# A change to a kernel

A Trainium2 kernel in raw Bass. Each change is traced through the code before it is run; then its result is given, and at the end why.

## The inputs

From the reference program:

~~~python
kernel_name = 'mk_hybrid_d1_jaxref_r4_18c4ee'
~~~

The reference program's inputs, by name, type and shape:

~~~text
L0_attn_a_x: float32 [16, 512, 256]
L0_attn_a_Wq: float32 [256, 256]
L0_attn_a_Wk: float32 [256, 256]
L0_attn_a_Wv: float32 [256, 256]
L0_attn_a_Wo: float32 [256, 256]
L0_attn_b_Wq: float32 [256, 256]
L0_attn_b_bq: float32 [256]
L0_attn_b_Wk: float32 [256, 256]
L0_attn_b_bk: float32 [256]
L0_attn_b_Wv: float32 [256, 256]
L0_attn_b_bv: float32 [256]
L0_attn_b_Wf: float32 [16, 256]
L0_attn_b_bf: float32 [16]
L0_attn_b_Wo: float32 [256, 256]
L0_attn_b_bo: float32 [256]
L0_ffn_router_w: float32 [64, 256]
L0_ffn_w_gate: float32 [64, 256, 192]
L0_ffn_w_up: float32 [64, 256, 192]
L0_ffn_w_down: float32 [64, 192, 256]
L0_ffn_ws_gate_up: float32 [256, 384]
L0_ffn_ws_down: float32 [192, 256]
~~~

## The kernel

This version passes the check below. Parts that the changes do not touch are left out, as marked.

~~~python
import math
import numpy as np
def wait(eng, sem, value):
    if not isinstance(value, int) or value > 0:
        eng.wait_ge(sem, value)
def passed_by(eng, passed):
    eng.sem_inc(passed, 1)
def walk(eng, total, trip, look_back, stages):
    deepest = max(lag for lag, _ in stages)
    lead = trip * -(-(deepest + look_back) // trip)
    def step(s, k, peeled):
        for lag, stage in stages:
            if not peeled or 0 <= s - lag < total:
                stage(s - lag, (k - lag) % trip)
    for s in range(lead):
        step(s, s % trip, True)
    with eng.Fori(lead // trip, total // trip) as i:
        for k in range(trip):
            step(i * trip + k, k, False)
    for s in range(total, total + deepest):
        step(s, s % trip, True)
def turns(n, k, trip):
    return n // trip if isinstance(n, int) else (n - k) // trip
Q_PARTS = (0, 0, 1, 1, 0, 2)
K_PARTS = (0, 1, 0, 1, 2, 0)
MAX_SLOTS = 3
LAYERS = 2
EDGE = 64
def operands(parts, q, k, b, f, slots):
    for tile, parts_of, half in ((q, Q_PARTS, 0), (k, K_PARTS, 2)):
        for slot in slots:
            src = parts[b, 4 * parts_of[slot] + half + f].rearrange("(g e d) t -> e d g t", e=2, d=16)
# ... lines 33 to 38 stand in the diff
    import concourse.bass as bass
# ... lines 40 to 46 stand in the diff
    SEQS = 16
    TILES = SEQS * TPB
    HALF = DK // 2
    with ExitStack() as ctx:
        def sb(name, shape, dt=fp32):
            return ctx.enter_context(nc.sbuf_tensor("a1_" + name, shape, dt))
        def pb(name, shape, dt=fp32):
            return ctx.enter_context(nc.psum_tensor("a1_" + name, shape, dt))
        def sem(name):
            return nc.alloc_semaphore("a1_" + name)
        w_rows = sb("w_rows", [P, 6, D])
        w_qk = sb("w_qk", [P, 2, 2 * D])
        w_v = sb("w_v", [P, 2, D])
        ident = const["ident_sb"]
# ... lines 61 to 69 left out
        shift = sb("shift", [P, TPB, 1])
        xn = sb("xn", [P, TPB, D])
        xnT = sb("xnT", [P, 2, 2, P])
        rot_cos = sb("rot_cos", [P, 2, 2 * D])
        rot_sin = sb("rot_sin", [P, 2, 2 * D])
        qk = sb("qk", [P, 2, 2 * D])
        v = sb("v", [P, 2, TPB, D])
        rest = sb("rest", [P, 2, 2 * D])
# ... lines 78 to 85 stand in the diff
        stats_done, mv_done, ve_done, rstd_done, xn_done = (sem(n) for n in ("stats_done", "mv_done", "ve_done", "rstd_done", "xn_done"))
        x_turned, xnT_done, qk_projected, v_projected, v_copied = (sem(n) for n in ("x_turned", "xnT_done", "qk_projected", "v_projected", "v_copied"))
# ... lines 88 to 94 stand in the diff
        def _(sp):
            sp.dma_start(ident[:], const["ident"]).then_inc(ident_in, 16)
            for i, w in enumerate((wq, wk, wv)):
                sp.dma_start(w_rows[:, 2 * i:2 * i + 2, :], w.rearrange("(c p) d -> p c d", p=P)).then_inc(w_in[i], 16)
            def load(n, k):
                j, u = k % TPB, k % 2
                wait(sp, xn_done, n - TRIP + 1)
# ... lines 102 to 105 left out
            def store_v(n, k):
                if k % TPB == TPB - 1:
                    sp.wait_ge(v_copied, n + 1)
                    first = (n - TPB + 1) * P
                    sp.dma_start(dram["v"][bass.ds(first, S), :].rearrange("(t p) d -> p t d", p=P), v[:, k // TPB]).then_inc(v_stored[k // TPB], 16)
            def store_parts(n, k):
                if k % TPB == TPB - 1:
                    sp.wait_ge(high_done, n + 1)
                    sp.wait_ge(mid_done, n + 1)
                    sp.wait_ge(low_done, n + 1)
                    sp.dma_start(dram["parts"][turns(n, k % TPB, TPB)].rearrange("g p t -> p g t"),
# ... lines 117 to 127 stand in the diff
        def _(pool):
# ... lines 129 to 134 stand in the diff
                nc.gpsimd.tensor_tensor(var_eps[:, u], mean_var[:, j, 1:2], eps[:], ALU.add).then_inc(ve_done, 1)
                pool.wait_ge(ve_done, n + 1)
                nc.gpsimd.tensor_tensor(rstd[:, j], var_eps[:, u], minus_half[:], ALU.pow).then_inc(rstd_done, 1)
            def split(n, k):
                j, u = k % TPB, k % 2
                pool.wait_ge(mid_done, n + 1)
                nc.gpsimd.tensor_tensor(parts[:, k // TPB, 2, :, j * P:(j + 1) * P], rest[:, u, :].rearrange("p (g t) -> p g t", g=4), parts[:, k // TPB, 1, :, j * P:(j + 1) * P],
                                        ALU.subtract).then_inc(low_done, 1)
            def rotated(n, k):
                j, u = k % TPB, k % 2
# ... lines 145 to 153 stand in the diff
                nc.vector.bn_stats(stats[:, u, :], xt[:, k, :]).then_inc(stats_done, 1)
                dve.wait_ge(stats_done, n + 1)
                wait(dve, xn_done, n - 3)
                passed_by(dve, dve_passed)
                nc.vector.bn_aggr(mean_var[:, j, :], stats[:, u, :]).then_inc(mv_done, 1)
            def centre(n, k):
# ... lines 160 to 162 left out
                nc.vector.tensor_scalar(shift[:, j], mean_var[:, j, 0:1], rstd[:, j], -1.0, ALU.mult, ALU.mult).then_inc(shift_done, 1)
            def rotate(n, k):
# ... lines 165 to 178 left out
            def remainder(n, k):
                j, u = k % TPB, k % 2
                dve.wait_ge(high_done, n + 1)
# ... lines 182 to 188 stand in the diff
                act.wait_ge(w_turned, i + 1)
                dst = w_qk[:, :, i * P:(i + 1) * P] if i < 4 else w_v[:, :, (i - 4) * P:(i - 3) * P]
                nc.scalar.activation(dst, ps_t[i % 2][:, 0:2, :], ACT.Copy).then_inc(w_copied, 1)
            def normalise(n, k):
# ... lines 193 to 195 left out
                nc.scalar.activation(xn[:, j, :], xt[:, k, :], ACT.Identity, bias=shift[:, j], scale=rstd[:, j]).then_inc(xn_done, 1)
            def evacuate_x(n, k):
# ... lines 198 to 200 left out
                nc.scalar.activation(xnT[:, u], ps_x[:], ACT.Copy).then_inc(xnT_done, 1)
                if isinstance(n, int) and n < len(ahead) / 2:
                    for held, source in ahead[2 * n:2 * n + 2]:
                        act.dma_start(held, source).then_inc(ahead_loaded, 16)
            def evacuate_v(n, k):
                j, u = k % TPB, k % 2
# ... lines 207 to 213 stand in the diff
                if j == 0:
                    wait(act, parts_stored[k // TPB], 16 * turns(n, k, TRIP))
                nc.scalar.activation(parts[:, k // TPB, 0, :, j * P:(j + 1) * P], ps_t[u][:], ACT.Copy).then_inc(high_done, 1)
            def middle(n, k):
                j, u = k % TPB, k % 2
                act.wait_ge(rest_done, n + 1)
                nc.scalar.activation(parts[:, k // TPB, 1, :, j * P:(j + 1) * P], rest[:, u, :].rearrange("p (g t) -> p g t", g=4), ACT.Copy).then_inc(mid_done, 1)
            walk(act, TILES, TRIP, TRIP, [(1, normalise), (7, middle), (2, evacuate_x), (3, evacuate_v), (5, high)])
            act.wait_ge(ahead_loaded, 16 * len(ahead))
        @block.tensor
        def _(pe):
# ... lines 225 to 233 left out
            def turn_x(n, k):
# ... lines 235 to 240 left out
            def project(n, k):
                j, u = k % TPB, k % 2
                pe.wait_ge(xnT_done, n + 1)
                wait(pe, rot_done, n - 1)
# ... lines 245 to 253 stand in the diff
                pe.wait_ge(qk_done, n + 1)
                wait(pe, rest_done, n - 1)
# ... lines 256 to 262 stand in the diff
    from contextlib import ExitStack
    fp32, bf16 = mybir.dt.float32, mybir.dt.bfloat16
    ALU, ACT, AX = mybir.AluOpType, mybir.ActivationFunctionType, mybir.AxisListType
    P, D, H, DK, S = 128, 256, 16, 16, 512
    SEQS, QT = 16, S // P
    PAIRS = H // 2
    PERIOD = 2 * PAIRS
    TOTAL = SEQS * PAIRS
    HALF = H // 2
    VW = 2 * DK
    PART_ROWS = MAX_SLOTS * DK
# ... lines 274 to 284 stand in the diff
    M_RING, S_RING = 3, 4
# ... lines 286 to 292 stand in the diff
            return ctx.enter_context(nc.sbuf_tensor("a2_" + name, shape, dt))
        def pb(name, shape, dt=fp32):
            return ctx.enter_context(nc.psum_tensor("a2_" + name, shape, dt))
# ... lines 296 to 312 stand in the diff
        att = sb("att", [P, 2, QT, D])
        attT = sb("attT", [P, 2, 4, P])
        xo = sb("xo", [P, 2, 2, D])
# ... lines 316 to 331 stand in the diff
        class Pair:
            def __init__(self, base, k):
                self.base, self.k = base, k
# ... lines 335 to 339 left out
        def turn_of(table, per_period, name, step):
            if isinstance(step.base, int):
                return table.get((name, PERIOD * step.base + step.k), -1)
            first = table[name, PERIOD + step.k]
# ... lines 344 to 347 left out
        def s_turn(name, step):
            return turn_of(S_AT, S_PERIOD, name, step)
        def m_bank(name, step):
            s = step.k if not isinstance(step.base, int) else PERIOD * step.base + step.k
            return ps_m[M_AT[name, s if isinstance(step.base, int) else PERIOD + s] % M_RING]
# ... lines 353 to 358 stand in the diff
                for lag, stage in stages:
                    if peeled and not 0 <= PERIOD * base + k - lag < TOTAL:
                        continue
                    stage(Pair(base, k - lag), Pair(base, k))
# ... lines 363 to 371 left out
        def _(sp):
            def load_qk(b, u, f, slots, loaded):
                for to, source in operands(dram["parts"], qs[u], ks[u], b, f, slots):
                    sp.dma_start(to, source).then_inc(loaded[u][f], 16)
            def scores_read(seq, f):
                wait(sp, s_filled, s_turn("score7", seq.ahead(4 * f + 3 + L_S)) + 1)
            def load_m(seq, u, f):
                wait(sp, m_drained, m_turn("shift", seq.ahead(4 * f + 3 + L_TURN)) + 1)
                for r in range(2):
                    row, at = PART_ROWS + r, r * 4
# ... lines 382 to 414 stand in the diff
                for u in range(2):
                    sequence(Pair(i, u * PAIRS), 2 * i + u, u, False)
            for b in (SEQS - 2, SEQS - 1):
# ... lines 418 to 420 left out
            sp.dma_start(const["ahead_x"][:].rearrange("p (t d) -> p t d", d=D), x_rows(x_out, 0)).then_inc(const["ahead_loaded"], 16)
        @block.gpsimd
# ... lines 423 to 434 stand in the diff
            for u in range(2):
# ... lines 436 to 442 stand in the diff
                passed_by(pool, pool_passed)
                nc.gpsimd.tensor_copy(high[:], row_max[:, group % 2]).then_inc(high_set, 1)
                pool.wait_ge(high_set, quarter(n))
                passed_by(pool, pool_passed)
                nc.gpsimd.tensor_copy(high_low[:, :, :, 0, :], high[:]).then_inc(high_wide, 1)
# ... lines 448 to 454 stand in the diff
                passed_by(pool, pool_passed)
                for r in range(2):
                    row, at = EDGE + PART_ROWS + r, HALF + r * 4
                    pool.dma_start(qs[n.u][row:row + 1, f * 4:(f + 1) * 4, 1, :], m_parts[at:at + 4, f, :]).then_inc(m_odd_loaded[f], 16)
            def spread(n, step):
                if n.p != 0:
                    return
                pool.wait_ge(v_loaded, eighth(n, 16))
                wait(pool, pv_done, n.count(2, -2 * PAIRS))
                passed_by(pool, pool_passed)
# ... lines 465 to 470 stand in the diff
                return n.base * (PERIOD // PAIRS * per) + (n.k // PAIRS + 1) * per
            def store(q):
                def stage(n, step):
# ... lines 474 to 476 left out
                    row = n.base * (2 * S) + (n.k // PAIRS) * S + q * 2 * P
                    pool.dma_start(x_out[bass.ds(row, 2 * P), :].rearrange("(t p) d -> p t d", p=P), xo[:, q]).then_inc(stored[q], 16)
                return stage
            walk_pairs(pool, [(L_TURN, split), (L_TURN, load_odd), (L_S, spread), (L_OUT[0] + 1, store(0)), (L_OUT[1] + 1, store(1))])
        @block.tensor
# ... lines 482 to 492 stand in the diff
                    wait(pe, m_drained, m_turn(names[1], step) + 1 - M_RING)
                    for e in range(2):
                        rows = slice(EDGE * e, EDGE * e + PART_ROWS)
                        nc.tensor.matmul(m_bank(names[e], step)[:], qs[u][rows, n.p, 0, t * P:(t + 1) * P], ks[u][rows, n.p, 0, :],
# ... lines 497 to 503 stand in the diff
                bank = m_bank("shift", step)
                for t in range(QT):
                    last = nc.tensor.transpose(bank[0:2 * HALF, t * P:(t + 1) * P], high_low[:, t].rearrange("p e r g -> p (e r g)"), ident[:])
                last.then_inc(m_filled, 1)
            def scores(t):
                def stage(n, step):
                    u = n.u
# ... lines 511 to 518 stand in the diff
                    wait(pe, s_drained, s_turn(names[1], step) + 1 - S_RING)
                    for layer, shift_rows in ((0, 0), (1, 2)):
                        for e in range(2):
                            rows = slice(EDGE * e, EDGE * e + PART_ROWS + shift_rows)
# ... lines 523 to 527 left out
            def mix_values(second):
                def stage(n, step):
                    t = 2 * (n.k % 2) + second
                    group = n.k // 2
                    if t == 0:
# ... lines 533 to 538 stand in the diff
                        last = nc.tensor.matmul(ps_o[VW * j:VW * (j + 1), :], va[n.u][:, t, (h0 + j) * VW:(h0 + j + 1) * VW],
                                                probs[:, group % 2, j, t, :], start=t == 0, stop=t == QT - 1)
                    last.then_inc(pv_done, 1)
                return stage
            def turn_output(n, step):
# ... lines 544 to 546 left out
                pe.wait_ge(o_copied, n.base * (PERIOD // 2) + group + 1)
# ... lines 548 to 552 left out
            def turn_att(q):
                def stage(n, step):
# ... lines 555 to 559 left out
                    for t in range(2):
                        for c in range(2):
                            at = (2 * t + c) * P
# ... lines 563 to 565 left out
            def project(q):
# ... lines 567 to 577 left out
            walk_pairs(pe, [(0, max_products(0)), (L_S, scores(0)), (L_S, scores(1)), (0, max_products(1)),
                            (L_OTURN, turn_output), (L_MIX + 1, mix_values(1)), (L_TURN, turn_shift),
                            (0, max_products(2)), (L_S, scores(2)), (L_S, scores(3)), (0, max_products(3)),
                            (L_ATT[0], turn_att(0)), (L_ATT[1], turn_att(1)), (L_OUT[0], project(0)), (L_OUT[1], project(1)), (L_MIX, mix_values(0))])
        @block.vector
# ... lines 583 to 595 stand in the diff
                wait(dve, m_even_loaded[f], n.base * 64 + n.k // PAIRS * 32)
                wait(dve, m_odd_loaded[f], n.base * 64 + n.k // PAIRS * 32)
                nc.vector.tensor_copy(m_parts[:, f, :], m_bank("shift", step)[0:2 * HALF, :]).then_inc(m_drained, 1)
# ... lines 599 to 610 left out
            def residual(q):
                def stage(n, step):
# ... lines 613 to 615 left out
                    if q == 0:
                        dve.wait_ge(xr_loaded[n.u], n.base * 16 + n.k // PERIOD * 16 + 16)
                    wait(dve, stored[q], n.base * 32 + n.k // PAIRS * 16)
# ... lines 619 to 621 left out
            walk_pairs(dve, [(0, maxima(0)), (0, maxima(1)), (L_OTURN, normalise), (L_TURN, copy_shift), (0, maxima(2)), (0, maxima(3)),
                             (L_OUT[0], residual(0)), (L_OUT[1], residual(1))], unrolled=2)
# ... lines 624 to 637 stand in the diff
                    if j == 0:
                        wait(act, pv_done, n.count(2, t + 1 - 2 * QT))
                    name = f"score{i}"
                    act.wait_ge(s_filled, s_turn(name, step) + 1)
                    nc.scalar.activation(probs[:, group % 2, j, t, :], s_bank(name, step)[:], ACT.Exp, scale=DK ** -0.5).then_inc(s_drained, 1)
# ... lines 643 to 659 left out
def moe_front(nc, tag, dram, x_in, x_out, const):
# ... lines 661 to 663 left out
    ALU, ACT, AX = mybir.AluOpType, mybir.ActivationFunctionType, mybir.AxisListType
    P, D, T, E, SF, CAP = 128, 256, 8192, 64, 192, 128
    SR = SF - P
    TILES, TPR = T // P, 4
    ROUNDS, S = TILES // TPR, TPR * P
    XB, RB = 3, 4
    OWN, EARLY_BUFFERS, KEPT_BUFFERS = 4, 4, 4
# ... lines 671 to 676 left out
    EARLY = ROUNDS // 2
    COUNTED = ROUNDS + L_GATE
    ASSIGN = [COUNTED + k // 2 for k in range(GROUPS)]
# ... lines 680 to 682 left out
    with ExitStack() as ctx:
        def sb(name, shape, dt=fp32):
            return ctx.enter_context(nc.sbuf_tensor(f"{tag}f_" + name, shape, dt))
        def pb(name, shape, dt=fp32):
            return ctx.enter_context(nc.psum_tensor(f"{tag}f_" + name, shape, dt))
        def sem(name):
            return nc.alloc_semaphore(f"{tag}f_" + name)
        w_gu, w_d = const["ws_gate_up_sb"], const["ws_down_sb"]
        ident, rw_rows, spare_row = const["ident_sb"], const["rw_rows"], const["spare_row_sb"]
# ... lines 692 to 700 left out
        early, at = const["early"], 0
# ... lines 702 to 716 left out
        row = in_early("k t d", [RB, TPR, D + E])
# ... lines 718 to 723 left out
        total = sb("total", [P, 2, TPR, 1])
# ... lines 725 to 742 left out
        setup, w_turned, w_copied, pad_stored = (sem(n) for n in ("setup", "w_turned", "w_copied", "pad_stored"))
# ... lines 744 to 1076 left out
def moe_experts(nc, tag, dram, x_out, const):
# ... lines 1078 to 1081 left out
    ALU, ACT, AX = mybir.AluOpType, mybir.ActivationFunctionType, mybir.AxisListType
    P, D, T, E, F = 128, 256, 8192, 64, 192
    PAIRS, C = E // 2, 2
    CD = 2 * F // P
    HALF = P // 2
    DK, H, VF, TERMS, FAR, NO_EXP = 16, 16, 256 + 16, 3, -1e30, -1e4
# ... lines 1088 to 1091 left out
        def sb(name, shape, dt=fp32):
            return ctx.enter_context(nc.sbuf_tensor(f"{tag}e_" + name, shape, dt))
        def pb(name, shape, dt=fp32):
            return ctx.enter_context(nc.psum_tensor(f"{tag}e_" + name, shape, dt))
        def sem(name):
            return nc.alloc_semaphore(f"{tag}e_" + name)
        ident, spare_row = const["ident_sb"], const["spare_row_sb"]
# ... lines 1099 to 1126 left out
        (masks_done, w_turned, w_copied) = (sem(n) for n in ("masks_done", "w_turned", "w_copied"))
# ... lines 1128 to 1345 left out
def forget_attention(nc, x_in, x_out, const):
# ... lines 1347 to 1350 left out
    ALU, ACT, AX = mybir.AluOpType, mybir.ActivationFunctionType, mybir.AxisListType
    P, D, H, DK, B = 128, 256, 16, 16, 8
    STEPS, COLS, GROUPS = 16, 8, 64
    SG = 4
    VB = 12
    VW = 2 * DK
    VF = D + H
    ROWS, HALVES, PAIR = 4, 2, 2
# ... lines 1359 to 1363 left out
    with ExitStack() as ctx:
        def sb(name, shape, dt=fp32):
            return ctx.enter_context(nc.sbuf_tensor("b_" + name, shape, dt))
        def pb(name, shape, dt=fp32):
            return ctx.enter_context(nc.psum_tensor("b_" + name, shape, dt))
        def sem(name):
            return nc.alloc_semaphore("b_" + name)
# ... lines 1371 to 1373 left out
        ident = const["ident_sb"]
# ... lines 1375 to 1387 left out
        xnT = sb("xnT", [P, 2, 2, SG * P])
# ... lines 1389 to 1407 left out
        ps_s = [pb(f"ps_s{u}", [P, HALVES, PAIR * P]) for u in range(ROWS)]
        ps_o = pb("ps_o", [P, 4, P])
# ... lines 1410 to 1678 left out
def held_constants(nc, ctx, a):
    from concourse import mybir
    fp32 = mybir.dt.float32
    P, D, E, SF, STEPS = 128, 256, 64, 192, 16
    held, ahead = {}, []
    def hold(name, shape):
        held[name] = ctx.enter_context(nc.sbuf_tensor("held_" + name, shape, fp32))
        return held[name]
    def rows(w):
# ... lines 1688 to 1692 left out
    source = a["L0_ffn_ws_gate_up"].rearrange("(c p) (h f) -> p c h f", p=P, h=2)
# ... lines 1694 to 1709 left out
    for name, parts in (("b_vf", "vf"), ("b_o", "o")):
        tile, at = hold(name, [P, sum(a["L0_attn_b_b" + m].shape[0] for m in parts)]), 0
# ... lines 1712 to 1718 left out
    for name, n in (("b_first_rows", P), ("b_terms", D + STEPS + D)):
        held[name] = ctx.enter_context(nc.sbuf_tensor("held_" + name, [P, n], mybir.dt.bfloat16))
# ... lines 1721 to 1723 left out
def program(nc, a):
# ... lines 1725 to 1727 left out
    P, D, T, E, SEQS, S = 128, 256, 8192, 64, 16, 512
    SPARE, F = P, 192
    OWN, EARLY, KEPT = 4, 4, 4
    GU, WD, DOWN = 2 * 2 * 2 * F, 2 * 2 * D, 2 * F // P * D
    def scratch(name, shape, dt=fp32):
        return nc.dram_tensor(name, shape, dt).ap()
    split = {"parts": scratch("parts", (SEQS, 12, P, S), bf16), "v": scratch("v", (T, D))}
# ... lines 1735 to 1738 left out
    def mixture(tag, x_in, x_out, x_stored):
        with (nc.sbuf_tensor(tag + "_slots", [P, E], u32) as slots, nc.sbuf_tensor(tag + "_slots_f", [P, E], fp32) as slots_f,
              nc.sbuf_tensor(tag + "_own", [P, OWN * (GU + WD) - WD], fp32) as own, nc.sbuf_tensor(tag + "_early", [P, EARLY * (GU + WD)], fp32) as early,
              nc.sbuf_tensor(tag + "_kept", [P, KEPT * (GU + WD)], fp32) as kept):
            buffers = []
            for memory, n in ((own, OWN), (early, EARLY), (kept, KEPT)):
                for k in range(n):
                    at = k * (GU + WD) - (WD if memory is own and k > 0 else 0)
# ... lines 1747 to 1752 left out
            with nc.cleanup_on_exit():
                moe_experts(nc, tag, routed, x_out, const)
# ... lines 1755 to 1767 stand in the diff
                attention_mix(nc, split, x0, x1, attention)
        mixture("m1", x1, x2, [(landed, 16 * SEQS) for landed in landing["x1_stored"]])
# ... lines 1770 to 1775 left out
def constants():
    P, S, DK, T = 128, 512, 16, 8192
# ... lines 1778 to 1780 left out
    item = np.arange(T // P)
# ... lines 1782 to 1812 left out
~~~

## The check

Each version is built for the chip and then run in the instruction-level simulator with its race detector on. The run must end, and the outputs must be finite and agree with the reference within bounds. A version can fail by a data race, a semaphore race, a deadlock, NaN or inf, wrong values, a read of memory that it has not written, or a refusal by the build. The simulator fills memory that was never written with NaN and refuses most reads of bytes that still belong to an earlier tile. The race detector takes semaphore waits and drains, with what follows from them, as order. Queue order serves between TensorE's matmuls and transposes, except in the row-tile case below; on another engine it does not order a compute instruction's write after an earlier compute instruction's read, whatever the distance. It also counts as data races, when nothing orders them, two engines on one PSUM bank and 32-partition quadrant, reads included; two matmuls from different row tiles of one tiling mode into one bank and quadrant; and two Pool instructions in which different Q7 cores both read or both write the same 16 partitions, the cores being counted from each operand's start partition. A wait on an engine's compute instruction covers its earlier compute instructions. Most reads of SBUF or PSUM bytes last written under another tensor's name are refused, padding included.

## Change 1, to the kernel above

~~~diff
--- before.py
+++ after.py
@@ -33,6 +33,15 @@
             for e in range(2):
                 row = EDGE * e + slot % MAX_SLOTS * 16
                 yield tile[row:row + 16, f * 4:(f + 1) * 4, slot // MAX_SLOTS, :], src[e]
+EARLY_PAIRS = 5
+EARLY_AT, TAIL_AT = 24, 66
+SHIFT_AT = EARLY_AT + 16
+def early_item(s):
+    if EARLY_AT <= s < EARLY_AT + 16:
+        return s - EARLY_AT
+    if TAIL_AT <= s < TAIL_AT + 4 * (EARLY_PAIRS - 4):
+        return 16 + s - TAIL_AT
+    return None
 def first_operands(parts, q, k, b, f):
     return operands(parts, q, k, b, f, range(MAX_SLOTS))
 def attention_project(nc, dram, x_in, wq, wk, wv, const, ahead):
@@ -40,7 +49,7 @@
     from concourse import mybir
     from contextlib import ExitStack
     fp32, bf16 = mybir.dt.float32, mybir.dt.bfloat16
-    ALU, ACT = mybir.AluOpType, mybir.ActivationFunctionType
+    ALU, ACT, AX = mybir.AluOpType, mybir.ActivationFunctionType, mybir.AxisListType
     P, D, H, DK = 128, 256, 16, 16
     TPB, TRIP = 4, 8
     S = TPB * P
@@ -78,8 +87,12 @@
         parts = const["second"][:, 0:2 * 3 * 4 * S].rearrange("p (u k g t) -> p u k g t", u=2, k=3, g=4)
         ps_x = pb("ps_x", [P, 2, P])
         ps_qk = [pb(f"ps_qk{u}", [P, 2 * D]) for u in range(2)]
-        ps_v = [pb(f"ps_v{u}", [P, D]) for u in range(2)]
+        ps_v = pb("ps_v", [P, D])
         ps_t = [pb(f"ps_t{u}", [P, 4, P]) for u in range(2)]
+        ps_e = [pb(f"ps_e{e}", [P, S]) for e in range(2)]
+        first_qs, first_ks = const["first_qs"], const["first_ks"]
+        row_max, high_max, high_low, m_parts = (const[n] for n in ("row_max", "high_max", "high_low", "m_parts"))
+        PART_ROWS, FILL_ROW, HEADS = MAX_SLOTS * DK, 32, H // 2
         ident_in, rope_in, w_in = sem("ident_in"), sem("rope_in"), [sem(f"w_in{i}") for i in range(3)]
         w_turned, w_copied, setup = sem("w_turned"), sem("w_copied"), sem("setup")
         x_loaded = [sem(f"x_loaded{k}") for k in range(TRIP)]
@@ -88,7 +101,9 @@
         rot_done, qk_done, qk_turned, high_done, rest_done, mid_done, low_done = (sem(n) for n in (
             "rot_done", "qk_done", "qk_turned", "high_done", "rest_done", "mid_done", "low_done"))
         v_stored, parts_stored = [sem(f"v_stored{u}") for u in range(2)], const["parts_stored"]
-        dve_passed, ahead_loaded, first_in = sem("dve_passed"), sem("ahead_loaded"), sem("first_in")
+        dve_passed, ahead_loaded, first_in = sem("dve_passed"), sem("ahead_loaded"), [sem(f"first_in{f}") for f in range(2)]
+        rows_set, early_filled, early_drained, pool_passed = (sem(n) for n in ("rows_set", "early_filled", "early_drained", "pool_passed"))
+        high_set, high_wide, low_set = (const[n] for n in ("high_set", "high_wide", "low_set"))
         shift_done = sem("shift_done")
         block = ctx.enter_context(nc.Block(no_gpsimd_drain=True))
         @block.sync
@@ -117,11 +132,26 @@
                                  parts[:, k // TPB].rearrange("p k g t -> p (k g) t")).then_inc(parts_stored[k // TPB], 16)
             def load_first(n, k):
                 if isinstance(n, int) and n in (5, 7):
+                    f = n // 2 - 2
                     sp.wait_ge(parts_stored[0], 16)
-                    for to, source in first_operands(dram["parts"], const["first_qs"], const["first_ks"], 0, n // 2 - 2):
-                        sp.dma_start(to, source).then_inc(first_in, 16)
-            walk(sp, TILES, TRIP, TRIP, [(0, load), (11, store_v), (14, store_parts), (14, load_first)])
-            sp.wait_ge(first_in, 16 * 24)
+                    for to, source in first_operands(dram["parts"], first_qs, first_ks, 0, f):
+                        sp.dma_start(to, source).then_inc(first_in[f], 16)
+                if isinstance(n, int) and n in (17, 19):
+                    f = n // 2 - 8
+                    sp.wait_ge(rows_set, 2)
+                    for to, source in operands(dram["parts"], first_qs, first_ks, 0, f, range(MAX_SLOTS, len(Q_PARTS))):
+                        sp.dma_start(to, source).then_inc(const["first_rest"][f], 16)
+            def load_shift(n, k):
+                if isinstance(n, int) and n == SHIFT_AT + 1:
+                    sp.wait_ge(early_drained, 33)
+                    for r in range(2):
+                        row, at = PART_ROWS + r, r * 4
+                        sp.dma_start(first_qs[row:row + 1, 0:4, 1, :], m_parts[at:at + 4, 0, :]).then_inc(const["m_even_loaded"][0], 16)
+            walk(sp, TILES, TRIP, 7 * TRIP - 14, [(0, load), (11, store_v), (14, store_parts), (14, load_first), (14, load_shift)])
+            for f in range(2):
+                sp.wait_ge(first_in[f], 16 * 12)
+                sp.wait_ge(const["first_rest"][f], 16 * 12)
+            sp.wait_ge(const["m_even_loaded"][0], 32)
             for s in range(2):
                 sp.wait_ge(v_stored[s], 16 * SEQS // 2)
         @block.gpsimd
@@ -129,6 +159,8 @@
             nc.gpsimd.memset(minus_half[:], -0.5).then_inc(setup, 1)
             nc.gpsimd.memset(eps[:], 1e-5).then_inc(setup, 1)
             pool.wait_ge(setup, 2)
+            nc.gpsimd.memset(first_ks[EDGE + FILL_ROW:2 * EDGE, :, 1, :], -1.0).then_inc(rows_set, 1)
+            pool.wait_ge(rows_set, 2)
             def inverse_deviation(n, k):
                 j, u = k % TPB, k % 2
                 pool.wait_ge(mv_done, n + 1)
@@ -145,9 +177,28 @@
                 pool.wait_ge(rot_done, n + 1)
                 wait(pool, qk_turned, n - 1)
                 nc.gpsimd.tensor_tensor(qk[:, u, :], rot_cos[:, u, :], rot_sin[:, u, :], ALU.add).then_inc(qk_done, 1)
-            walk(pool, TILES, TRIP, TRIP, [(0, inverse_deviation), (4, rotated), (7, split)])
+            def split_maxima(n, k):
+                if isinstance(n, int) and n == SHIFT_AT - 4:
+                    pool.wait_ge(early_drained, 32)
+                    passed_by(pool, pool_passed)
+                    nc.gpsimd.tensor_copy(high_max[:], row_max[:, 0]).then_inc(high_set, 1)
+                    pool.wait_ge(high_set, 1)
+                    passed_by(pool, pool_passed)
+                    nc.gpsimd.tensor_copy(high_low[:, :, :, 0, :], high_max[:]).then_inc(high_wide, 1)
+                    pool.wait_ge(high_wide, 1)
+                    nc.gpsimd.tensor_tensor(high_low[:, :, :, 1, :], row_max[:, 0], high_low[:, :, :, 0, :], ALU.subtract).then_inc(low_set, 1)
+            def load_shift(n, k):
+                if isinstance(n, int) and n == SHIFT_AT:
+                    pool.wait_ge(early_drained, 33)
+                    passed_by(pool, pool_passed)
+                    for r in range(2):
+                        row, at = EDGE + PART_ROWS + r, HEADS + r * 4
+                        pool.dma_start(first_qs[row:row + 1, 0:4, 1, :], m_parts[at:at + 4, 0, :]).then_inc(const["m_odd_loaded"][0], 16)
+            walk(pool, TILES, TRIP, 6 * TRIP - 7, [(0, inverse_deviation), (4, rotated), (7, split), (5, split_maxima), (7, load_shift)])
+            pool.wait_ge(const["m_odd_loaded"][0], 32)
         @block.vector
         def _(dve):
+            nc.vector.memset(first_ks[FILL_ROW:EDGE, :, 1, :], -1.0).then_inc(rows_set, 1)
             def statistics(n, k):
                 j, u = k % TPB, k % 2
                 dve.wait_ge(x_loaded[k], 16 * (turns(n, k, TRIP) + 1))
@@ -182,7 +233,18 @@
                 wait(dve, low_done, n - 1)
                 nc.vector.tensor_tensor(rest[:, u, :].rearrange("p (g t) -> p g t", g=4), ps_t[u][:], parts[:, k // TPB, 0, :, j * P:(j + 1) * P],
                                         ALU.subtract).then_inc(rest_done, 1)
-            walk(dve, TILES, TRIP, TRIP, [(0, statistics), (4, rotate), (6, remainder), (1, centre)])
+            def early_maxima(n, k):
+                item = early_item(n + 9) if isinstance(n, int) else None
+                if item is not None:
+                    p, t = divmod(item, 4)
+                    for e in range(2):
+                        dve.wait_ge(early_filled, 2 * item + e + 1 + (item >= 16))
+                        nc.vector.tensor_reduce(row_max[:, p // 4, t, e, p % 4:p % 4 + 1], ps_e[e][:], AX.X, ALU.max).then_inc(early_drained, 1)
+            def copy_shift(n, k):
+                if isinstance(n, int) and n == SHIFT_AT - 7:
+                    dve.wait_ge(early_filled, 33)
+                    nc.vector.tensor_copy(m_parts[:, 0, :], ps_e[0][0:2 * HEADS, :]).then_inc(early_drained, 1)
+            walk(dve, TILES, TRIP, 6 * TRIP - 9, [(0, statistics), (4, rotate), (6, remainder), (1, centre), (9, early_maxima), (9, copy_shift)])
         @block.scalar
         def _(act):
             for i in range(6):
@@ -207,7 +269,7 @@
                 act.wait_ge(v_projected, n + 1)
                 if j == 0:
                     wait(act, v_stored[k // TPB], 16 * turns(n, k, TRIP))
-                nc.scalar.activation(v[:, k // TPB, j, :], ps_v[u][:], ACT.Copy).then_inc(v_copied, 1)
+                nc.scalar.activation(v[:, k // TPB, j, :], ps_v[:], ACT.Copy).then_inc(v_copied, 1)
             def high(n, k):
                 j, u = k % TPB, k % 2
                 act.wait_ge(qk_turned, n + 1)
@@ -245,9 +307,9 @@
                 for c in range(2):
                     last = nc.tensor.matmul(ps_qk[u][:], xnT[:, u, c, :], w_qk[:, c, :], start=c == 0, stop=c == 1)
                 last.then_inc(qk_projected, 1)
-                wait(pe, v_copied, n - 1)
+                wait(pe, v_copied, n)
                 for c in range(2):
-                    last = nc.tensor.matmul(ps_v[u][:], xnT[:, u, c, :], w_v[:, c, :], start=c == 0, stop=c == 1)
+                    last = nc.tensor.matmul(ps_v[:], xnT[:, u, c, :], w_v[:, c, :], start=c == 0, stop=c == 1)
                 last.then_inc(v_projected, 1)
             def turn_qk(n, k):
                 j, u = k % TPB, k % 2
@@ -256,7 +318,24 @@
                 for g in range(4):
                     last = nc.tensor.transpose(ps_t[u][:, g, :], qk[:, u, g * P:(g + 1) * P], ident[:])
                 last.then_inc(qk_turned, 1)
-            walk(pe, TILES, TRIP, TRIP, [(2, turn_x), (3, project), (5, turn_qk)])
+            def early_products(n, k):
+                item = early_item(n + 9) if isinstance(n, int) else None
+                if item is not None:
+                    p, t = divmod(item, 4)
+                    if t == 0:
+                        pe.wait_ge(first_in[p // 4], 16 * 12)
+                    wait(pe, early_drained, 2 * item + (item >= 16))
+                    for e in range(2):
+                        rows = slice(EDGE * e, EDGE * e + PART_ROWS)
+                        nc.tensor.matmul(ps_e[e][:], first_qs[rows, p, 0, t * P:(t + 1) * P], first_ks[rows, p, 0, :],
+                                         start=True, stop=True).then_inc(early_filled, 1)
+            def turn_shift(n, k):
+                if isinstance(n, int) and n == SHIFT_AT - 8:
+                    pe.wait_ge(low_set, 1)
+                    for t in range(TPB):
+                        last = nc.tensor.transpose(ps_e[0][0:2 * HEADS, t * P:(t + 1) * P], high_low[:, t].rearrange("p e r g -> p (e r g)"), ident[:])
+                    last.then_inc(early_filled, 1)
+            walk(pe, TILES, TRIP, 6 * TRIP - 9, [(2, turn_x), (3, project), (5, turn_qk), (9, early_products), (9, turn_shift)])
 def attention_mix(nc, dram, x_in, x_out, const):
     import concourse.bass as bass
     from concourse import mybir
@@ -274,11 +353,11 @@
     FILL_ROW = 32
     L_TURN, L_S, L_MIX, L_OCOPY, L_OTURN = 1, 5, 7, 8, 10
     L_ATT, L_OUT, L_STORE = (10, 12), (11, 13), 14
-    def turns_in_order(order, total):
+    def turns_in_order(order, total, done):
         at, n = {}, 0
         for s in range(total):
             for name, lag, every, phase in order:
-                if 0 <= s - lag < TOTAL and (s - lag) % every == phase:
+                if 0 <= s - lag < TOTAL and (s - lag) % every == phase and s - lag >= done.get(name, 0):
                     at[name, s] = n
                     n += 1
         return at
@@ -286,7 +365,8 @@
     M_ORDER = ([(f"max{i}", 0, 1, 0) for i in range(4)] + [("output", L_OTURN, 2, 1), ("shift", L_TURN, 4, 3)]
                + [(f"max{i}", 0, 1, 0) for i in range(4, 8)] + [(f"out{q}", L_OUT[q], PAIRS, PAIRS - 1) for q in range(2)])
     S_ORDER = [(f"score{i}", L_S, 1, 0) for i in range(8)] + [(f"att{q}", L_ATT[q], PAIRS, PAIRS - 1) for q in range(2)]
-    M_AT, S_AT = turns_in_order(M_ORDER, TOTAL + 16), turns_in_order(S_ORDER, TOTAL + 16)
+    EARLY_DONE = dict({f"max{i}": EARLY_PAIRS for i in range(8)}, shift=4)
+    M_AT, S_AT = turns_in_order(M_ORDER, TOTAL + 16, EARLY_DONE), turns_in_order(S_ORDER, TOTAL + 16, {})
     M_PERIOD, S_PERIOD = 2 * (8 * PAIRS + 2 + PAIRS // 2 + 2), 2 * (8 * PAIRS + 2)
     with ExitStack() as ctx:
         def sb(name, shape, dt=fp32):
@@ -296,17 +376,13 @@
         def sem(name):
             return nc.alloc_semaphore("a2_" + name)
         woT = sb("woT", [P, 2, D])
-        fill = sb("fill", [P, 1])
         ident, wo_rows = const["ident_sb"], const["wo_rows"]
         qs = [const["first_qs"], const["second"][:, 0:H * S].rearrange("p (g l t) -> p g l t", g=PAIRS, l=LAYERS)]
         ks = [const["first_ks"], const["second"][:, H * S:].rearrange("p (g l t) -> p g l t", g=PAIRS, l=LAYERS)]
         vs = sb("vs", [P, QT, D])
         va = [sb(f"va{u}", [P, QT, H * VW]) for u in range(2)]
         xr = [sb(f"xr{u}", [P, QT, D]) for u in range(2)]
-        row_max = sb("row_max", [P, 2, QT, 2, 4])
-        high = sb("high", [P, QT, 2, 4], bf16)
-        high_low = sb("high_low", [P, QT, 2, 2, 4])
-        m_parts = sb("m_parts", [2 * HALF, 2, S], bf16)
+        row_max, high, high_low, m_parts = (const[n] for n in ("row_max", "high_max", "high_low", "m_parts"))
         probs = sb("probs", [P, 2, 4, QT, S])
         o_sb = sb("o_sb", [P, 2, S])
         rden = sb("rden", [P, 2, QT, 4])
@@ -316,16 +392,16 @@
         ps_m = [pb(f"ps_m{u}", [P, S]) for u in range(M_RING)]
         ps_s = [pb(f"ps_s{u}", [P, S]) for u in range(S_RING)]
         ps_o = pb("ps_o", [P, S])
-        w_turned, w_copied, fill_set = sem("w_turned"), sem("w_copied"), sem("fill_set")
-        rows_set = [sem(f"rows_set{u}") for u in range(2)]
+        w_turned, w_copied = sem("w_turned"), sem("w_copied")
+        rows_set = sem("rows_set")
         va_zeroed, va_ones = sem("va_zeroed"), sem("va_ones")
         first_loaded = [[sem(f"first_loaded{u}{f}") for f in range(2)] for u in range(2)]
-        rest_loaded = [[sem(f"rest_loaded{u}{f}") for f in range(2)] for u in range(2)]
+        rest_loaded = [const["first_rest"], [sem(f"rest_loaded1{f}") for f in range(2)]]
         v_loaded, va_done, pool_passed = sem("v_loaded"), sem("va_done"), sem("pool_passed")
         xr_loaded = [sem(f"xr_loaded{u}") for u in range(2)]
-        m_even_loaded, m_odd_loaded = ([sem(f"m_{e}_loaded{f}") for f in range(2)] for e in ("even", "odd"))
+        m_even_loaded, m_odd_loaded = const["m_even_loaded"], const["m_odd_loaded"]
         m_filled, m_drained, s_filled, s_drained = sem("m_filled"), sem("m_drained"), sem("s_filled"), sem("s_drained")
-        high_set, high_wide, low_set = sem("high_set"), sem("high_wide"), sem("low_set")
+        high_set, high_wide, low_set = (const[n] for n in ("high_set", "high_wide", "low_set"))
         pv_done, o_copied, rden_done = sem("pv_done"), sem("o_copied"), sem("rden_done")
         stored = const["x1_stored"]
         block = ctx.enter_context(nc.Block(no_gpsimd_drain=True))
@@ -353,6 +429,10 @@
         def s_bank(name, step):
             s = step.k if not isinstance(step.base, int) else PERIOD * step.base + step.k
             return ps_s[S_AT[name, s if isinstance(step.base, int) else PERIOD + s] % S_RING]
+        def shifted_early(n):
+            return isinstance(n.base, int) and n.base == 0 and n.k == 3
+        def reduced_early(n):
+            return isinstance(n.base, int) and n.base == 0 and n.k < EARLY_PAIRS
         def walk_pairs(eng, stages, unrolled=1):
             deepest = max(lag for lag, _ in stages)
             def step(base, k, peeled):
@@ -382,33 +462,32 @@
                     sp.dma_start(qs[u][row:row + 1, f * 4:(f + 1) * 4, 1, :], m_parts[at:at + 4, f, :]).then_inc(m_even_loaded[f], 16)
             def sequence(seq, b, u, last):
                 before = seq.ahead(-PAIRS)
-                first = isinstance(b, int) and b == 0
-                if first:
+                if isinstance(b, int) and b == 0:
+                    sp.dma_start(vs[:], x_rows(dram["v"], b)).then_inc(v_loaded, 16)
+                    for k in range(2):
+                        sp.wait_ge(const["parts_stored"][k], 16 * SEQS // 2)
+                    for f in range(2):
+                        load_qk(b + 1, 1 - u, f, range(MAX_SLOTS), first_loaded)
+                    sp.wait_ge(rows_set, 2)
+                    for f in range(2):
+                        load_qk(b + 1, 1 - u, f, range(MAX_SLOTS, len(Q_PARTS)), rest_loaded)
+                else:
+                    if not last:
+                        scores_read(before, 0)
+                        load_qk(b + 1, 1 - u, 0, range(MAX_SLOTS), first_loaded)
+                        load_qk(b + 1, 1 - u, 0, range(MAX_SLOTS, len(Q_PARTS)), rest_loaded)
                     load_m(seq, u, 0)
-                if not last:
-                    scores_read(before, 0)
-                    load_qk(b + 1, 1 - u, 0, range(MAX_SLOTS), first_loaded)
-                    if first:
-                        sp.wait_ge(rows_set[1], 2)
-                    load_qk(b + 1, 1 - u, 0, range(MAX_SLOTS, len(Q_PARTS)), rest_loaded)
-                if not first:
-                    load_m(seq, u, 0)
-                wait(sp, va_done, b)
-                sp.dma_start(vs[:], x_rows(dram["v"], b)).then_inc(v_loaded, 16)
-                if not last:
-                    scores_read(before, 1)
-                    load_qk(b + 1, 1 - u, 1, range(MAX_SLOTS), first_loaded)
-                    load_qk(b + 1, 1 - u, 1, range(MAX_SLOTS, len(Q_PARTS)), rest_loaded)
+                    wait(sp, va_done, b)
+                    sp.dma_start(vs[:], x_rows(dram["v"], b)).then_inc(v_loaded, 16)
+                    if not last:
+                        scores_read(before, 1)
+                        load_qk(b + 1, 1 - u, 1, range(MAX_SLOTS), first_loaded)
+                        load_qk(b + 1, 1 - u, 1, range(MAX_SLOTS, len(Q_PARTS)), rest_loaded)
                 load_m(seq, u, 1)
                 wait(sp, m_drained, m_turn("out1", before.ahead(-1 + L_OUT[1])) + 1)
                 sp.dma_start(xr[u][:], x_rows(x_in, b)).then_inc(xr_loaded[u], 16)
             def x_rows(t, b):
                 return t[bass.ds(b * S, S), :].rearrange("(t p) d -> p t d", p=P)
-            sp.wait_ge(rows_set[0], 2)
-            for f in range(2):
-                load_qk(0, 0, f, range(MAX_SLOTS, len(Q_PARTS)), rest_loaded)
-            for u in range(2):
-                sp.wait_ge(const["parts_stored"][u], 16 * SEQS // 2)
             for b in range(4):
                 sequence(Pair(b // 2, b % 2 * PAIRS), b, b % 2, False)
             with sp.Fori(2, SEQS // 2 - 1) as i:
@@ -423,12 +502,6 @@
         def _(pool):
             def heads_of(u):
                 return va[u][:].rearrange("p t (h w) -> p t h w", w=VW)
-            nc.gpsimd.memset(fill[:], -1.0).then_inc(fill_set, 1)
-            pool.wait_ge(fill_set, 1)
-            for e in range(2):
-                at = slice(EDGE * e + FILL_ROW, EDGE * (e + 1))
-                nc.gpsimd.memset(ks[0][at, :, 1, :], -1.0).then_inc(rows_set[0], 1)
-            pool.wait_ge(rows_set[0], 2)
             for u in range(2):
                 nc.gpsimd.memset(va[u][:], 0.0).then_inc(va_zeroed, 1)
             pool.wait_ge(va_zeroed, 2)
@@ -436,7 +509,7 @@
                 nc.gpsimd.memset(heads_of(u)[:, :, :, DK:DK + 1], 1.0).then_inc(va_ones, 1)
             pool.wait_ge(va_ones, 2)
             def split(n, step):
-                if n.k % 4 != 3:
+                if n.k % 4 != 3 or shifted_early(n):
                     return
                 group = n.k // 4
                 pool.wait_ge(m_drained, m_turn("max7", n) + 1)
@@ -448,7 +521,7 @@
                 pool.wait_ge(high_wide, quarter(n))
                 nc.gpsimd.tensor_tensor(high_low[:, :, :, 1, :], row_max[:, group % 2], high_low[:, :, :, 0, :], ALU.subtract).then_inc(low_set, 1)
             def load_odd(n, step):
-                if n.k % 4 != 3:
+                if n.k % 4 != 3 or shifted_early(n):
                     return
                 f = n.p // 4
                 pool.wait_ge(m_drained, m_turn("shift", step) + 1)
@@ -465,6 +538,13 @@
                 for t in range(QT):
                     last = nc.gpsimd.tensor_copy(heads_of(n.u)[:, t, :, 0:DK], vs[:, t, :].rearrange("p (h d) -> p h d", d=DK))
                 last.then_inc(va_done, 1)
+                if isinstance(n.base, int) and n.base == 0 and n.k == 0:
+                    for k in range(2):
+                        pool.wait_ge(const["parts_stored"][k], 16 * SEQS // 2)
+                    pool.wait_ge(va_done, 1)
+                    for e in range(2):
+                        nc.gpsimd.memset(ks[1][EDGE * e + FILL_ROW:EDGE * (e + 1), :, 1, :], -1.0).then_inc(rows_set, 1)
+                    pool.wait_ge(rows_set, 2)
             def quarter(n):
                 return n.base * (PERIOD // 4) + n.k // 4 + 1
             def eighth(n, per):
@@ -482,11 +562,13 @@
         def _(pe):
             for c in range(2):
                 for i in range(2):
-                    last = nc.tensor.transpose(ps_s[0][:, (2 * c + i) * P:(2 * c + i + 1) * P], wo_rows[:, i, c * P:(c + 1) * P], ident[:])
+                    last = nc.tensor.transpose(ps_o[:, (2 * c + i) * P:(2 * c + i + 1) * P], wo_rows[:, i, c * P:(c + 1) * P], ident[:])
             last.then_inc(w_turned, 1)
             def max_products(t):
                 def stage(n, step):
                     u = n.u
+                    if reduced_early(n):
+                        return
                     if n.p % 4 == 0 and t == 0:
                         wait(pe, first_loaded[u][n.p // 4], 16 * 4 * MAX_SLOTS * (n.base + u))
                     names = [f"max{2 * t + e}" for e in range(2)]
@@ -497,7 +579,7 @@
                                          start=True, stop=True).then_inc(m_filled, 1)
                 return stage
             def turn_shift(n, step):
-                if n.p % 4 != 3:
+                if n.p % 4 != 3 or shifted_early(n):
                     return
                 pe.wait_ge(low_set, n.base * (PERIOD // 4) + n.k // 4 + 1)
                 wait(pe, m_drained, m_turn("shift", step) + 1 - M_RING)
@@ -511,8 +593,8 @@
                     if n.p % 4 == 0 and t == 0:
                         f = n.p // 4
                         pe.wait_ge(rest_loaded[u][f], 16 * 4 * (len(Q_PARTS) - MAX_SLOTS) * (n.base + n.k // PERIOD + 1))
-                        pe.wait_ge(rows_set[u], 2)
-                        pe.wait_ge(w_copied, 1)
+                        if u == 1:
+                            pe.wait_ge(rows_set, 2)
                         pe.wait_ge(m_even_loaded[f], n.base * 64 + n.k // PAIRS * 32 + 32)
                         pe.wait_ge(m_odd_loaded[f], n.base * 64 + n.k // PAIRS * 32 + 32)
                     names = [f"score{2 * t + e}" for e in range(2)]
@@ -533,6 +615,7 @@
                         pe.wait_ge(s_drained, s_turn("score7", n.ahead(1 + L_S)) + 1)
                         wait(pe, o_copied, n.base * (PERIOD // 2) + group)
                         if n.p == 0:
+                            pe.wait_ge(w_copied, 1)
                             pe.wait_ge(va_done, n.base * 2 + n.k // PAIRS + 1)
                     h0 = 4 * (n.p // 2)
                     for j in range(4):
@@ -583,13 +666,15 @@
         def _(dve):
             def maxima(t):
                 def stage(n, step):
+                    if reduced_early(n):
+                        return
                     for e in range(2):
                         name = f"max{2 * t + e}"
                         dve.wait_ge(m_filled, m_turn(name, step) + 1)
                         nc.vector.tensor_reduce(row_max[:, n.k // 4 % 2, t, e, n.p % 4:n.p % 4 + 1], m_bank(name, step)[:], AX.X, ALU.max).then_inc(m_drained, 1)
                 return stage
             def copy_shift(n, step):
-                if n.p % 4 != 3:
+                if n.p % 4 != 3 or shifted_early(n):
                     return
                 f = n.p // 4
                 dve.wait_ge(m_filled, m_turn("shift", step) + 1)
@@ -624,14 +709,7 @@
         @block.scalar
         def _(act):
             act.wait_ge(w_turned, 1)
-            nc.scalar.activation(woT[:], ps_s[0][:].rearrange("p (c a) -> p c a", c=2), ACT.Copy).then_inc(w_copied, 1)
-            act.wait_ge(fill_set, 1)
-            for k in range(2):
-                act.wait_ge(const["parts_stored"][k], 16 * SEQS // 2)
-            for e in range(2):
-                at = slice(EDGE * e + FILL_ROW, EDGE * (e + 1))
-                source = fill[at, :].rearrange("p (g t) -> p g t", g=1).to_broadcast([EDGE - FILL_ROW, PAIRS, S])
-                nc.scalar.activation(ks[1][at, :, 1, :], source, ACT.Copy).then_inc(rows_set[1], 1)
+            nc.scalar.activation(woT[:], ps_o[:].rearrange("p (c a) -> p c a", c=2), ACT.Copy).then_inc(w_copied, 1)
             def exponentials(i):
                 def stage(n, step):
                     group, j, t = n.k // 2, 2 * (n.k % 2) + i % 2, i // 2
@@ -1755,13 +1833,17 @@
     with nc.cleanup_on_exit(), ExitStack() as ctx:
         held, ahead = held_constants(nc, ctx, a)
         landing = {name: [nc.alloc_semaphore(f"{name}{k}") for k in range(2)] for name in (
-            "parts_stored", "x1_stored", "m1_shared_stored", "m2_shared_stored")}
+            "parts_stored", "first_rest", "m_even_loaded", "m_odd_loaded", "x1_stored", "m1_shared_stored", "m2_shared_stored")}
         landing["x3_stored"] = [nc.alloc_semaphore(f"x3_stored{k}") for k in range(8)]
+        landing.update((name, nc.alloc_semaphore(name)) for name in ("high_set", "high_wide", "low_set"))
         landing["ahead_loaded"] = nc.alloc_semaphore("ahead_loaded")
         ahead_x = landing["ahead_x"] = ctx.enter_context(nc.sbuf_tensor("ahead_x", [P, WD], fp32))
         with (nc.sbuf_tensor("first_qs", [P, 8, LAYERS, S], bf16) as first_qs, nc.sbuf_tensor("first_ks", [P, 8, LAYERS, S], bf16) as first_ks,
-              nc.sbuf_tensor("second", [P, 2 * 16 * S], bf16) as second):
-            attention = dict(held, **landing, first_qs=first_qs, first_ks=first_ks, second=second)
+              nc.sbuf_tensor("second", [P, 2 * 16 * S], bf16) as second,
+              nc.sbuf_tensor("row_max", [P, 2, 4, 2, 4], fp32) as row_max, nc.sbuf_tensor("high_max", [P, 4, 2, 4], bf16) as high_max,
+              nc.sbuf_tensor("high_low", [P, 4, 2, 2, 4], fp32) as high_low, nc.sbuf_tensor("m_parts", [16, 2, S], bf16) as m_parts):
+            attention = dict(held, **landing, first_qs=first_qs, first_ks=first_ks, second=second,
+                             row_max=row_max, high_max=high_max, high_low=high_low, m_parts=m_parts)
             with nc.cleanup_on_exit():
                 attention_project(nc, split, x0, a["L0_attn_a_Wq"], a["L0_attn_a_Wk"], a["L0_attn_a_Wv"], dict(a, **attention), ahead)
             with nc.cleanup_on_exit():
~~~

### Trace

1. The hunks in order.
- `early_item`: steps 24..39 give items 0..15, steps 66..69 items 16..19; `SHIFT_AT` = 40.
- `attention_project`: `ps_v` becomes one bank; two new banks `ps_e`; `first_in` splits by f; new semaphores `rows_set`, `early_filled`, `early_drained`, `pool_passed`.
- SP: rest loads into `first_qs`/`first_ks`, `load_shift`, longer lead.
- Pool: memset of `first_ks[96:128]`, `split_maxima`, `load_shift`.
- DVE: memset of `first_ks[32:64]`, `early_maxima`, `copy_shift`.
- ACT/PE: single `ps_v`, wait `v_copied, n`; `early_products`, `turn_shift`.
- `attention_mix`: `M_AT` skips five pairs and one shift; four buffers and several semaphores come from `const`; SP prologue reordered; `ks[1]` fill moves to Pool; the Wo transpose moves to `ps_o`.
- `program`: allocates those buffers and semaphores.

2. PSUM: `ps_x` 1, `ps_qk` 2, `ps_v` 1, `ps_t` 2, `ps_e` 2 make 8 banks, fitting. `wait(pe, v_copied, n)` holds projection n until copy n−1 has read `ps_v`; the copy waits `v_projected, n + 1`.

3. Which steps are peeled? `lead = trip * ceil((deepest + look_back) / trip)`. SP: 14 + 42 = 56; Pool: 7 + 41 = 48; DVE and PE: 9 + 39 = 48. The tail runs s = 64..64+deepest−1.
- PE/DVE early stages have lag 9, so `n + 9` = s. Steps 24..39 are peeled (n = 15..30). Steps 66..69 lie in the tail 64..72 with n = 57..60 < 64, so they run as ints.
- PE `turn_shift`: n = 32, s = 41. DVE `copy_shift`: n = 33, s = 42. Pool `split_maxima`: n = 36, s = 41; Pool `load_shift`: n = 40, s = 47 < 48. SP `load_shift`: n = 41, s = 55 < 56. SP rest loads: s = 31, 33.
Every stage is emitted exactly once.

4. Counts. Item i ≤ 15: PE waits `early_drained` 2i, fills to 2i+1 and 2i+2; DVE waits 2i+e+1. After item 15 both stand at 32. The transpose makes `early_filled` 33, the copy makes `early_drained` 33. Item 16: PE waits 33, fills 34, 35; DVE waits 32+e+1+1 = 34, 35. Item 19: PE waits 39, DVE waits 40, 41. Each semaphore has one incrementing engine. The two row tiles (partitions 0 and 64) write different banks.

5. Does the transpose overwrite `ps_e[0]` while DVE reduces it? `turn_shift` waits `low_set` 1, which follows Pool's `early_drained` 32, covering all 32 reductions. Item 16 writes `ps_e[0]` after 33, the copy. Items 16..19 write `row_max[:, 1]` only, while Pool read `row_max[:, 0]`.

6. A cycle? PE step 41 blocks on `low_set`. Pool's step 41 first runs `inverse_deviation(41)`, needing DVE `statistics(41)`, which needs `xn_done` 38 (ACT `normalise(37)`, step 38) and `x_loaded` for tile 41; then `rotated(37)`, needing `qk_turned` 36 from `turn_qk(35)` at step 40 and DVE `rotate(37)` at step 41, which depends on PE `project(37)` at step 40; then `split(34)`, needing `mid_done` 35 from ACT `middle(34)` at step 41. All precede PE's step 41. DVE blocks at the end of step 42 on `early_filled` 33, which that chain supplies. SP must issue load 41 at its step 41: its earlier waits include `store_v(27)`, `store_parts(27)` and `rows_set`, all long met, and the load itself waits `xn_done` 34, from ACT `normalise(33)` at step 34. PE at step 24 needs `first_in[0]` 192, issued at SP step 19, which needs tile 3's parts. No cycle appears; lines 160–178 and 193–200 hold some waits and are left out.

7. `sp.wait_ge(parts_stored[0], 16)` at SP steps 19 and 21: the second store on that semaphore is tile 11, step 25, issued later. Unambiguous. The rest loads read `parts[0]` in DRAM after that same wait. Sequence 0 is not rewritten.

8. Fill rows. DVE writes `first_ks[32:64, :, 1]`, Pool `[96:128, :, 1]`; slot 5 loads rows 32..47 and 96..111 of layer 1 over them after `sp.wait_ge(rows_set, 2)`. Two engines increment, but 2 is the full total, and both waiters ask for 2. Early products read layer 0 only, rows 0..47 and 64..111, written by slots 0..2. A bf16 memset on DVE from partition 32 over 32 partitions starts on a quadrant.

9. `m_parts[:, 0]` is read by SP and Pool DMAs after `early_drained` 33; destination rows 48, 49, 112, 113 of layer 1 do not overlap the slot loads. Each issuer waits for its 32 before the block ends. In the mix, `scores` for pair 0 waits `m_even_loaded[0]` 32, `m_odd_loaded[0]` 32 and `rest_loaded[0][0]` 16·4·3·1 = 192: already met. The semaphores are allocated in `program`, outside the inner cleanup. `copy_shift` at pair 11 waits 32 for f = 0, consistent; `quarter` for pair 7 is 2, after the early 1.

10. Mix turn numbers. `M_AT` drops 41 turns, with order otherwise unchanged; each engine skips exactly those stages (`n.k < 5`, `n.k == 3`, base 0). The reference for loop trips is `PERIOD + step.k`, steps 15 and up, uniformly shifted. `m_bank` in loops uses that period's bank; `M_PERIOD` = 144 is a multiple of 3. `m_turn("max7", n)` for pair 7 exists; for pair 3 it is skipped. Lines 344–347 are left out. The first max product is pair 5: wait `m_turn("max1") + 1 − 3` = −1, no wait. `ps_m` has no earlier user in this block.

11. `ps_o`. Transposes write it; ACT copies it; the first `mix_values` matmul follows `pe.wait_ge(w_copied, 1)` under `t == 0`, `n.p == 0`. `mix_values(1)` has lag 8, so pair 0's `mix_values(0)` at step 7 comes first. `project` reads `woT` later on PE, behind that wait. `scores` no longer share `ps_s[0]` with the Wo turn.

12. `ks[1]` fill. `second` aliases `parts`, so it must follow the stores: Pool waits `parts_stored` 128 on both. `pool.wait_ge(va_done, 1)` separates it from the copies and `rows_set` 2 from later Pool work. The two memsets follow each other with start partitions 32 and 96, so cores counted from the start write different partitions; nothing shares 16 partitions. SP waits `rows_set` 2 before the rest loads; that needs `spread(0)` at step 5, needing `v_loaded`, issued first. Layer-0 loads do not overlap the fill. SP's `load_m(seq, 0, 1)` follows; Pool's `split` for pair 7 comes at step 8, after `spread`. For b = 1, `wait(sp, va_done, 1)` guards `vs`, and `scores_read(before, f)` guards `qs[0]`.

13. The early Pool chain: `tensor_copy` into `high_max`, wait `high_set`, copy, wait `high_wide`, subtract. Later mix overwrites of `row_max[:, 0]` (pair 8) and `high_low` (pair 7) lie past the block boundary. `row_max[:, 1]` column 0 comes from items 16..19, columns 1..3 from pairs 5..7, all under one tensor name.

14. No fault was found in the printed lines. The riskiest new access is the transpose into `ps_e[0]` over the last reductions, closed by `pe.wait_ge(low_set, 1)` through `pool.wait_ge(early_drained, 32)`. Residual risk lies in the unseen waits and SBUF growth of about 2.5 KiB in the first phase. The forecast is a pass.

Verdict before the run: it passes the check (chance of passing: 77 in 100).

### Result

The version passed the check. It also gave the right result on a Trainium2 chip.

## Why change 1 passed

A near version failed with a data race:

~~~text
PsumBankConflict: PSUM bank conflict (core 0): Activation READ(a1_ps_v) and the earlier PE WRITE(a1_ps_v) both use PSUM bank 3, partitions 0-31, and nothing orders them: the earlier instruction is PE instruction #26 and engine Activation is only synchronized with PE instructions through #20.
Prior Instruction I-2392 :  PE Matmult out=[dt.float32@a1_ps_v_set+256:[[512, 128], [1, 256]]] in=[dt.float32@a1_w_v_set+256:[[512, 128], [1, 256]], dt.float32@a1_xnT_set+384:[[512, 128], [1, 128]]] start_tensor_calc=False stop_tensor_calc=True tile_size=(128, 128) tile_position=(0, 0)  update:S[a1_v_projected]++1
[cut]
~~~

From that version to this one:

~~~diff
--- before.py
+++ after.py
@@ -88,6 +88,5 @@
         ps_x = pb("ps_x", [P, 2, P])
         ps_qk = [pb(f"ps_qk{u}", [P, 2 * D]) for u in range(2)]
-        ps_v_bank = pb("ps_v", [P, 2, D])
-        ps_v = [ps_v_bank[:, u, :] for u in range(2)]
+        ps_v = pb("ps_v", [P, D])
         ps_t = [pb(f"ps_t{u}", [P, 4, P]) for u in range(2)]
         ps_e = [pb(f"ps_e{e}", [P, S]) for e in range(2)]
@@ -271,5 +270,5 @@
                 if j == 0:
                     wait(act, v_stored[k // TPB], 16 * turns(n, k, TRIP))
-                nc.scalar.activation(v[:, k // TPB, j, :], ps_v[u][:], ACT.Copy).then_inc(v_copied, 1)
+                nc.scalar.activation(v[:, k // TPB, j, :], ps_v[:], ACT.Copy).then_inc(v_copied, 1)
             def high(n, k):
                 j, u = k % TPB, k % 2
@@ -309,7 +308,7 @@
                     last = nc.tensor.matmul(ps_qk[u][:], xnT[:, u, c, :], w_qk[:, c, :], start=c == 0, stop=c == 1)
                 last.then_inc(qk_projected, 1)
-                wait(pe, v_copied, n - 1)
+                wait(pe, v_copied, n)
                 for c in range(2):
-                    last = nc.tensor.matmul(ps_v[u][:], xnT[:, u, c, :], w_v[:, c, :], start=c == 0, stop=c == 1)
+                    last = nc.tensor.matmul(ps_v[:], xnT[:, u, c, :], w_v[:, c, :], start=c == 0, stop=c == 1)
                 last.then_inc(v_projected, 1)
             def turn_qk(n, k):
~~~

The change needs two new banks for `ps_e`. With them added to the earlier kernel's tiles the demand would be nine banks (`ps_x` 1, `ps_qk` 2, `ps_v` 2, `ps_t` 2, `ps_e` 2) where there are eight, so this change shrinks `ps_v` to one bank. That is where it could most easily break.

The deciding rule is from the Trainium skill, "PSUM — Partial Sum Buffer": two engines on one bank and quadrant collide even at different addresses, so the guard goes by bank. The check counts the same as a race.

The near version packed both halves into `pb("ps_v", [P, 2, D])`, 2 × 256 × 4 = 2048 bytes, one bank, and kept `wait(pe, v_copied, n - 1)`. That wait orders projection n only after copy n−2, so it can overlap copy n−1. The message agrees: an Activation read of `a1_ps_v` against I-2392, a PE write at `+256` (half u = 1) in bank 3, likely tile 0's copy against tile 1's projection. Before the change the same wait sufficed because each `ps_v[u]` had its own bank.

`wait(pe, v_copied, n)` puts projection n after copy n−1, and `act.wait_ge(v_projected, n + 1)` puts copy n after projection n, so the engines alternate strictly.

The trace in hindsight. Step 2 decided it: eight banks, and `wait(pe, v_copied, n)` with the `v_projected` wait close the single `ps_v`. Step 14 ranked the `ps_e[0]` transpose riskiest; the near run points to `ps_v`.

Step 11 holds: with `t = 2 * (n.k % 2) + second`, pair 0's `mix_values(0)` has `t == 0` and lag 7, ahead of `mix_values(1)` at lag 8. Step 6 is false in one detail: `store_parts(27)` has lag 14, so it runs in SP step 41 after `load(41)`, and the last `store_parts` wait before that load is for tile 23, at step 37. The slip is harmless, since the load depends on less than the step says.

Steps 6 and 10 rested on left-out lines. The pass settles the doubts on unseen waits and SBUF growth.

To carry over. When two double-buffered PSUM tiles are merged into one bank to free space, check that the matmul's wait covers the immediately preceding copy out of that bank, not the one two trips back; separate columns of one bank give no protection.
